# A change to a kernel

A Trainium2 kernel in raw Bass. Each change is traced through the code before it is run; then its result is given, and at the end why.

## The inputs

From the reference program:

~~~python
kernel_name = 'mk_adaln_d1_jaxref_r8_395dfc'
_drawn_inputs = setup_inputs
def setup_inputs(seed: int=0):
    np.random.seed(seed)
    _w = jnp.asarray
    def _L0_attn_setup():
        import jax, jax.numpy as jnp
        import numpy as np
        HEADS = 16
        KV_HEADS = 4
        DIM_HEAD = 64
        SCALE = DIM_HEAD ** (-0.5)
        def _rotate_half(x):
            x1, x2 = jnp.split(x, 2, axis=-1)
            return jnp.concatenate((-x2, x1), axis=-1)
        def _rope_freqs(n, d):
            inv_freq = 1.0 / 10000.0 ** (jnp.arange(0, d, 2, dtype=jnp.float32) / d)
            freqs = jnp.einsum('i,j->ij', jnp.arange(n, dtype=jnp.float32), inv_freq)
            return jnp.concatenate((freqs, freqs), axis=-1)
        key = jax.random.key(seed)
        ks = jax.random.split(key, 4)
        b, n, dim = (2, 256, 128)
        inner = HEADS * DIM_HEAD
        s = dim ** (-0.5)
        return {'x': jax.random.normal(ks[0], (b, n, dim), jnp.float32), 'Wq': jax.random.normal(ks[1], (dim, inner), jnp.float32) * s, 'Wkv': jax.random.normal(ks[2], (dim, DIM_HEAD * KV_HEADS * 2), jnp.float32) * s, 'Wo': jax.random.normal(ks[3], (inner, dim), jnp.float32) * s, 'bo': jnp.zeros((dim,), jnp.float32)}
    _L0_attn_in = _L0_attn_setup()
    def _L0_ffn_setup():
        import jax, jax.numpy as jnp
        import numpy as np
        def _binarize(w):
            alpha = jax.lax.stop_gradient(jnp.mean(jnp.abs(w), axis=1, keepdims=True))
            bw = alpha * jnp.sign(w)
            return w + jax.lax.stop_gradient(bw - w)
        key = jax.random.key(seed)
        k1, k2, k3, k4, k5 = jax.random.split(key, 5)
        D, H = (128, 512)
        x = jax.random.normal(k1, (64, 196, D), dtype=jnp.float32)
        w1 = jax.random.normal(k2, (H, D), dtype=jnp.float32) * 0.02
        b1 = jax.random.normal(k3, (H,), dtype=jnp.float32) * 0.02
        w2 = jax.random.normal(k4, (D, H), dtype=jnp.float32) * 0.02
        b2 = jax.random.normal(k5, (D,), dtype=jnp.float32) * 0.02
        return {'x': x, 'w1': w1, 'b1': b1, 'w2': w2, 'b2': b2}
    _L0_ffn_in = _L0_ffn_setup()
    _L0_c = _w((lambda *s: np.random.randn(*s).astype(np.float32) * 0.05)(16, 128))
    _L0_wmod = _w((lambda *s: np.random.randn(*s).astype(np.float32) * 0.05)(128, 6 * 128) * 128 ** (-0.5))
    _d = {'L0_attn_x': _L0_attn_in['x'], 'L0_attn_Wq': _L0_attn_in['Wq'], 'L0_attn_Wkv': _L0_attn_in['Wkv'], 'L0_attn_Wo': _L0_attn_in['Wo'], 'L0_attn_bo': _L0_attn_in['bo'], 'L0_ffn_w1': _L0_ffn_in['w1'], 'L0_ffn_b1': _L0_ffn_in['b1'], 'L0_ffn_w2': _L0_ffn_in['w2'], 'L0_ffn_b2': _L0_ffn_in['b2'], 'L0_c': _L0_c, 'L0_wmod': _L0_wmod}
    _x0 = _d['L0_attn_x']
    _d['L0_attn_x'] = jax.random.normal(jax.random.fold_in(jax.random.key(seed), 1), (16, 256, 128), dtype=_x0.dtype)
    del _x0
    return _d
def setup_inputs(seed=0):
    import zlib
    import numpy as np
    out = dict(_drawn_inputs(seed))
    spreads = {'L0_attn_bo': (0.0, 0.325)}
    factors = {'L0_ffn_w1': 6.708, 'L0_ffn_b1': 8.0, 'L0_ffn_w2': 6.502, 'L0_ffn_b2': 8.0}
    for name, (base, spread) in spreads.items():
        noise = np.random.default_rng([zlib.crc32(name.encode()), seed]).standard_normal(out[name].shape)
        drawn = base * np.exp(spread * noise) if base else spread * noise
        out[name] = jnp.asarray(drawn.astype(out[name].dtype))
    for name, factor in factors.items():
        out[name] = (out[name] * factor).astype(out[name].dtype)
    return out
~~~

## The kernel

This version passes the check below. Parts that the changes do not touch are left out, as marked.

~~~python
from contextlib import ExitStack
import numpy as np
import concourse.bass as bass
from concourse import mybir
F32 = mybir.dt.float32
F32R = mybir.dt.float32r
ALU = mybir.AluOpType
ACT = mybir.ActivationFunctionType
AX = mybir.AxisListType
P = 128
B, N, D = 16, 256, 128
C = N // P
HEADS, KV, DH = 16, 4, 64
GROUP = HEADS // KV
INNER = HEADS * DH
PAIRS = HEADS // 2
QK = HEADS + KV
WIDE = (HEADS + 2 * KV) * DH
FF = 512
KF = FF // P
SCALE = DH ** -0.5
EPS = 1e-5
UNITS = [
# ... lines 24 to 32 left out
ALL_UNITS = [(slot, u) for slot, units in enumerate(UNITS) for u in units]
LATE_UNITS = ([("qt", s) for s in range(4, PAIRS)] + [("s", h) for h in range(4, HEADS)] + [("mT", q) for q in range(1, 4)]
              + [("bc", s) for s in range(4)])
OUT_UNITS = [("bc", s) for s in range(4, PAIRS)] + [("yT", 0), ("yT", 1), ("zT", 0)]
QKV_ORDER = [(0, 2), (1, 2), (0, 0), (1, 0), (0, 1), (1, 1)]
# ... lines 38 to 48 left out
    return banks
UNIT_BANK = unit_banks()
TAIL_BANK = {u: (u[1] % 2 if u[0] == "bc" else int(u[0] == "zT")) for u in OUT_UNITS}
STATISTICS_AT, NORMALISE_AT, RECIPROCALS_AT = 4, 6, (5, 2)
SIGNS_AT = 4
SPLIT_PAIRS = (1, 3, 4, 5, 7)
WORK = [("un",), ("scores", 0), ("scores", 1), ("pv", 0), ("pv", 1), ("pv", 2), ("pv", 3)]
class Step:
    def __init__(self, t, odd, **holds):
        self.t, self.odd, self.holds = t, odd, holds
        self.number = 2 * t + odd if isinstance(t, int) else None
    def __getattr__(self, name):
        return self.holds.get(name, False)
    def count(self, per, more, batch=0):
        return self.t * (2 * per) + (per * (self.odd + batch) + more)
    def batch(self, ahead):
        return self.t * 2 + (self.odd + ahead)
    def par(self, ahead):
        return (self.odd + ahead) % 2
def attention_steps(eng, body):
    body(Step(-1, 1, prep=True, norm=True))
    body(Step(0, 0, attn=True, prep=True, norm=True))
    with eng.Fori(0, B // 2 - 2) as t:
        body(Step(t, 1, attn=True, prep=True, out=True, norm=True))
        body(Step(t, 2, attn=True, prep=True, out=True, norm=True))
    body(Step(B // 2 - 2, 1, attn=True, prep=True, out=True, norm=True))
    body(Step(B // 2 - 2, 2, attn=True, prep=True, out=True, norm=True))
    body(Step(B // 2 - 1, 1, attn=True, out=True))
    body(Step(B // 2, 0, out=True, tail=True))
def mlp_steps(eng, body, first=False):
    def mlp_step(t, odd):
        n = 2 * t + odd
        body(Step(t, odd, norm=n < B - 2, mod=-1 <= n < B - 1, ff1=0 <= n < B, ff2=1 <= n <= B, store=n >= 2))
    if first:
        mlp_step(-1, 0)
        mlp_step(-1, 1)
        mlp_step(0, 0)
        return
    for n in range(1, 4):
        mlp_step(n // 2, n % 2)
    with eng.Fori(2, B // 2 - 1) as t:
        for odd in range(2):
            body(Step(t, odd, norm=True, mod=True, ff1=True, ff2=True, store=True))
    for n in range(B - 2, B + 2):
        mlp_step(n // 2, n % 2)
def has(st, u):
    return st.out if u in OUT_UNITS else st.attn if u in LATE_UNITS else st.prep
def ahead(u):
    return -1 if u in OUT_UNITS else 0 if u in LATE_UNITS else 1
def units(st, slot):
    return [(k, u) for k, (s, u) in enumerate(ALL_UNITS) if s == slot and has(st, u)]
def slot_order(st, s):
    held = {"scores": st.attn, "pv": st.attn if s >= 1 else st.out, "un": st.attn if s >= 2 else st.out}
    rest, order = units(st, s), []
    for w in WORK:
        if held[w[0]]:
            order.append((None, w))
            if rest and w[0] in ("scores", "pv"):
                order.append(rest.pop(0))
    return order + rest
# ... lines 109 to 112 left out
def nth_unit(st, place):
    mine = sum(has(st, u) for _, u in ALL_UNITS[:place + 1])
    every, late, out = len(ALL_UNITS), len(LATE_UNITS), len(OUT_UNITS)
    first = every - out - late
    if st.number == -1:
        return mine
    if st.number == 0:
        return first + mine
    if st.tail:
        return first + (every - out) + (B - 2) * every + late + out + mine
    return st.count(every, first + (every - out) - every + mine)
def bank(st, place):
    return TAIL_BANK[ALL_UNITS[place][1]] if st.tail else UNIT_BANK[place]
def last_in_bank(st, place):
    for k in range(place - 1, -1, -1):
        if has(st, ALL_UNITS[k][1]) and bank(st, k) == bank(st, place):
            return ALL_UNITS[k][1], 0
    if st.number == -1:
        return None
    before = Step(0, 0, prep=not st.tail, attn=st.number != 0, out=st.number != 0)
    for k in range(len(ALL_UNITS) - 1, -1, -1):
        if UNIT_BANK[k] == bank(st, place) and has(before, ALL_UNITS[k][1]):
            assert st.tail or ALL_UNITS[k][1] not in OUT_UNITS
            return ALL_UNITS[k][1], 1
def adaln_layer(nc, x, wq, wkv, wo, bo, w1, b1, w2, b2, c, wmod, cos, sin, out):
    ctx = ExitStack()
    with ctx:
        def sb(name, shape, dt=F32):
            return ctx.enter_context(nc.sbuf_tensor(name, shape, dt))
        def sem(name):
            return ctx.enter_context(nc.semaphore(name))
        ident = sb("ident", [P, P])
# ... lines 145 to 161 left out
        mod = sb("mod", [P, 6, B])
# ... lines 163 to 165 left out
        gb_alpha = sb("gb_alpha", [P, B])
        gb_b2 = sb("gb_b2", [P, B])
        stats = sb("stats", [P, C, 6])
# ... lines 169 to 173 left out
        h_t = sb("h_t", [P, N])
        h_hi = [sb(f"h_hi{i}", [P, N], F32R) for i in range(2)]
        h_lo = [sb(f"h_lo{i}", [P, N], F32R) for i in range(2)]
        rot_a = [sb(f"rot_a{i}", [P, 8, DH]) for i in range(2)]
# ... lines 178 to 185 left out
        q_hilo = [sb(f"q_hilo{i}", [P, HEADS, N], F32R) for i in range(2)]
        q_him = [sb(f"q_him{i}", [DH + 1, 4, N], F32R) for i in range(2)]
        neg_max_t = [sb(f"neg_max_t{i}", [4 * C, P], F32R) for i in range(2)]
        probs = [sb(f"probs{i}", [P, C, 2, N]) for i in range(2)]
        probs_hi = [sb(f"probs_hi{i}", [P, C, 2, N], F32R) for i in range(2)]
        probs_lo = [sb(f"probs_lo{i}", [P, C, 2, N], F32R) for i in range(2)]
# ... lines 192 to 199 left out
        z_sb = sb("z_sb", [P, N])
        s1t = sb("s1t", [P, KF, P], F32R)
        start_sb = probs[1][:, :, :, :].rearrange("p c h i -> p (c h i)")
        wmod_sb, c_sb, c_silu = start_sb[:, 0:6 * D], start_sb[0:B, 6 * D:7 * D], start_sb[0:B, 7 * D:8 * D]
        sign1 = probs[0][:, 0, :, :].rearrange("p h (k d) -> p (h k) d", k=2)
        sign2 = probs[0][:, 1, :, :].rearrange("p h i -> p (h i)")
        s2t = w_all[:, 0:FF].rearrange("p (k f) -> p k f", k=KF)
        g_sb, g_hi, g_lo = ([part[i][:, :, :, :].rearrange("p c h i -> p (c h) i") for i in range(2)]
                            for part in (probs, probs_hi, probs_lo))
        s2r = q_hilo[0][:, 0:2, :].rearrange("p a (b d) -> p (a b) d", b=2)
        neg_max = [w_all[:, 2 * FF + i * P:2 * FF + (i + 1) * P] for i in range(4)]
        y_sb = [w_all[:, FF + i * C * D:FF + (i + 1) * C * D].rearrange("p (c d) -> p c d", c=C) for i in range(2)]
        def banks(name, n):
            return [ctx.enter_context(nc.psum_tensor(f"{name}{i}", [P, 512], F32)) for i in range(n)]
        score_ps, o_ps, unit_ps = banks("score_ps", 2), banks("o_ps", 2), banks("unit_ps", 4)
        mlp_xt_ps, mlp_zt_ps, ff1_ps = score_ps[0], score_ps[1], [unit_ps[2:4], unit_ps[0:2]]
        x0_in, x_in, wq_in, wo_in, rope_in = sem("x0_in"), sem("x_in"), sem("wq_in"), sem("wo_in"), sem("rope_in")
        c_in, wmod_in, ffw_in, bias_in = sem("c_in"), sem("wmod_in"), sem("ffw_in"), sem("bias_in")
        consts_ready, ident_zero, ident_ready = sem("consts_ready"), sem("ident_zero"), sem("ident_ready")
# ... lines 219 to 234 left out
        scores_full, probs_ready, pv_done = sem("scores_full"), sem("probs_ready"), sem("pv_done")
        pool_lo_ready = sem("pool_lo_ready")
        o_un_ready, recip_ready, recip_hi_ready, recip_lo_ready, o_t_ready = (
            sem("o_un_ready"), sem("recip_ready"), sem("recip_hi_ready"), sem("recip_lo_ready"), sem("o_t_ready"))
        sums_in = [sem(f"sums_in{i}") for i in range(2)]
        recip_in = [sem(f"recip_in{i}") for i in range(2)]
        z_ready, x2_ready = sem("z_ready"), sem("x2_ready")
        mlp_xt_full, mlp_h_ready, mlp_h_hi_ready, mlp_h_lo_ready = (
            sem("mlp_xt_full"), sem("mlp_h_ready"), sem("mlp_h_hi_ready"), sem("mlp_h_lo_ready"))
        ff1_done, gelu_done, ff2_done, mlp_z_ready, mlp_zt_full, y_ready = (
            sem("ff1_done"), sem("gelu_done"), sem("ff2_done"), sem("mlp_z_ready"), sem("mlp_zt_full"), sem("y_ready"))
        s2r_ready, g_hi_ready, pool_g_lo_ready, dve_g_lo_ready = (
            sem("s2r_ready"), sem("g_hi_ready"), sem("pool_g_lo_ready"), sem("dve_g_lo_ready"))
        y_out = [sem(f"y_out{i}") for i in range(2)]
        block = ctx.enter_context(nc.Block())
        @block.sync
# ... lines 251 to 284 left out
            def step(st):
                if st.attn:
                    maxima(st, 1, 0)
                if st.out:
                    gather_sums(st, 1, -1)
                if st.attn:
                    high_parts(st, 2, 0)
                if st.out:
                    spread_reciprocals(st, 1, -1)
                if st.attn:
                    maxima(st, 2, 0)
                    high_parts(st, 3, 0)
                    maxima(st, 3, 0)
                    gather_sums(st, 0, 0)
                    spread_reciprocals(st, 0, 0)
                if st.prep:
                    high_parts(st, 0, 1)
                    maxima(st, 0, 1)
                    high_parts(st, 1, 1)
# ... lines 304 to 312 left out
        def _(pool):
            pool.memset(ident[:, :], 0.0).then_inc(ident_zero, 1)
            pool.memset(minus_half[:, :], -0.5).then_inc(consts_ready, 1)
            pool.wait_ge(ident_zero, 1)
            pool.affine_select(out=ident[:, :], in_=ident[:, :], compare_op=ALU.not_equal, fill=1.0,
                               base=0, pattern=[[-1, P]], channel_multiplier=1).then_inc(ident_ready, 1)
            for i in range(2):
                pool.memset(v_hi[i][:, :, :, DH:DH + 1].bitcast(F32), 1.0)
                pool.memset(v_whole[i][:, :, :, DH:DH + 1], 1.0)
                pool.memset(v_lo[i][:, :, :, DH:DH + 1].bitcast(F32), 0.0).then_inc(consts_ready, 1)
            def rsqrt(done):
                pool.wait_ge(ln_var, done)
                pool.tensor_tensor(rstd[:, :], var_eps[:, :], minus_half[:, :], ALU.pow).then_inc(ln_rstd, 1)
            pool.wait_ge(consts_ready, 5)
            def rotation(st, ch, n, part):
                k, heads = QKV_ORDER.index((ch, n)), 4 if n == 2 else 8
                total = rot_sum[k % 2][:, 0:heads, :]
                high, low = (qk_rot[:, ch, 8 * n:8 * n + heads, i, :] for i in range(2))
                if part == 0:
                    pool.wait_ge(rot_parts, st.count(6, k + 1, 1))
                    if st.number != -1 or k >= 2:
                        pool.wait_ge(rot_ready, st.count(6, k - 1, 1))
                    pool.tensor_tensor(total, rot_a[k % 2][:, 0:heads, :], rot_b[k % 2][:, 0:heads, :],
                                       ALU.add).then_inc(rot_summed, 1)
                if part == 1:
                    pool.wait_ge(rot_high, st.count(6, k + 1, 1))
                    pool.tensor_tensor(low, total, high.bitcast(F32), ALU.subtract).then_inc(rot_ready, 1)
            def step(st):
                for s in range(PAIRS):
                    if st.norm and s == STATISTICS_AT + 1:
                        rsqrt(st.count(1, 1, 2))
                    for place, w in slot_order(st, s):
                        if w == ("scores", 1) and s in SPLIT_PAIRS:
                            for jc in range(C):
                                pool.wait_ge(probs_ready, st.count(16, 2 * s + jc + 1))
                                pool.tensor_tensor(probs_lo[s % 2][:, jc, :, :], probs[s % 2][:, jc, :, :],
                                                   probs_hi[s % 2][:, jc, :, :].bitcast(F32),
                                                   ALU.subtract).then_inc(pool_lo_ready, 1)
                        if w[0] == "qkv":
                            rotation(st, *w[1:], 0)
                            k = QKV_ORDER.index(w[1:])
                            if not st.attn and 1 <= k <= 3:
                                rotation(st, *QKV_ORDER[k - 1], 1)
                        if w == ("scores", 1):
                            for w in rotated(st, s, False):
                                rotation(st, *w, 1)
                    for w in rotated(st, s, True):
                        if QKV_ORDER.index(w) >= 3:
                            rotation(st, *w, 1)
            rsqrt(1)
            attention_steps(pool, step)
            def mlp_step(st):
                if st.norm and st.number != -2:
                    rsqrt(st.count(1, B + 1, 2))
                if st.ff2:
                    pool.wait_ge(g_hi_ready, st.count(1, 1, -1))
                    pool.tensor_tensor(g_lo[st.par(-1)][:, 0:3, :], g_sb[st.par(-1)][:, 0:3, :],
                                       g_hi[st.par(-1)][:, 0:3, :].bitcast(F32), ALU.subtract).then_inc(pool_g_lo_ready, 1)
            mlp_steps(pool, mlp_step, first=True)
            mlp_steps(pool, mlp_step)
        @block.scalar
        def _(act):
            act.wait_ge(c_in, 16)
# ... lines 376 to 381 left out
            act.wait_ge(ident_ready, 1)
            act.activation(ident_r[:, :], ident[:, :], ACT.Copy).then_inc(ident_r_ready, 1)
            def unit(st, place, u):
                kind, ps, par = u[0], unit_ps[bank(st, place)], st.par(ahead(u))
                if kind in ("s", "zT", "bc") or (kind == "qkv" and u[2] != 2) or u == ("yT", 0):
                    return
                act.wait_ge(unit_full, nth_unit(st, place))
# ... lines 389 to 423 left out
            def signs():
                for half in range(2):
                    act.activation(select[32 * half:32 * half + 32, :, :],
                                   ident[0:32, 0:PAIRS].unsqueeze(2).broadcast_to([32, PAIRS, DH]), ACT.Copy).then_inc(select_ready, 1)
                act.wait_ge(mod_steps, 8)
                act.wait_ge(ffw_in, 32)
                act.activation(sign1[:, :, :], w1_sb[:, :, :], ACT.Sign).then_inc(signs_ready, 1)
                act.activation(sign2[:, :], w2_sb[:, :], ACT.Sign).then_inc(signs_ready, 1)
                act.wait_ge(sign_ps, 1)
                act.activation(s1t[:, :, :], score_ps[0][:, :].rearrange("p (k f) -> p k f", k=KF), ACT.Copy).then_inc(signs_t_ready, 1)
                act.activation(s2t[:, :, :], score_ps[1][:, :].rearrange("p (k f) -> p k f", k=KF), ACT.Copy).then_inc(signs_t_ready, 1)
            def mlp_step(st):
                if st.number == -2:
                    act.activation(s2r[:, :, :], s2t[:, :, :], ACT.Copy).then_inc(s2r_ready, 1)
                if st.number == 0:
                    act.wait_ge(alpha_ready, 1)
                if st.mod:
                    b = st.batch(1)
                    act.wait_ge(mlp_xt_full, st.count(1, 1, 1))
                    if st.number != -1:
                        act.wait_ge(mlp_h_lo_ready, st.count(1, 0, 1))
                    act.activation(h_t[:, :], mlp_xt_ps[:, 0:N], ACT.Identity, scale=mod[:, 4, bass.ds(b, 1)],
                                   bias=mod[:, 3, bass.ds(b, 1)]).then_inc(mlp_h_ready, 1)
                if st.store:
                    b, par = st.batch(-2), st.par(0)
                    act.wait_ge(ff2_done, st.count(1, 1, -2))
                    act.activation(z_sb[:, :], o_ps[par][:, 0:N], ACT.Identity, scale=gb_alpha[:, bass.ds(b, 1)],
                                   bias=gb_b2[:, bass.ds(b, 1)]).then_inc(mlp_z_ready, 1)
                if st.ff1:
                    act.wait_ge(ff1_done, st.count(1, 1))
                    for k in range(KF):
                        act.activation(g_sb[st.par(0)][:, k, :], ff1_ps[st.par(0)][k // 2][:, (k % 2) * N:(k % 2) * N + N],
                                       ACT.Gelu, scale=alpha1[:, k:k + 1], bias=b1_sb[:, k:k + 1]).then_inc(gelu_done, 1)
            def step(st):
                for s in range(PAIRS):
                    for place, w in slot_order(st, s):
                        if place is not None:
                            unit(st, place, w)
                        elif w[0] == "scores":
                            jc = w[1]
                            act.wait_ge(scores_full, st.count(16, 2 * s + jc + 1))
                            ins = act.activation(probs[s % 2][:, jc, :, :].rearrange("p h i -> p (h i)"),
                                                 score_ps[jc][:, :], ACT.Exp, scale=SCALE)
                            if s in SPLIT_PAIRS:
                                ins = act.activation(probs_hi[s % 2][:, jc, :, :].rearrange("p h i -> p (h i)"),
                                                     score_ps[jc][:, :], ACT.Exp, scale=SCALE)
                            ins.then_inc(probs_ready, 1)
                        elif w[0] == "un":
                            act.wait_ge(pv_done, st.count(8, s - 1))
                            act.activation(o_un[:, (s - 2) % 8, :, :].rearrange("p h i -> p (h i)"), o_ps[s % 2][0:DH + 1, :],
                                           ACT.Copy).then_inc(o_un_ready, 1)
                        if w == ("scores", 1):
                            for w in rotated(st, s, False):
                                rotation_high(st, *w)
                    for w in rotated(st, s, True):
                        rotation_high(st, *w)
                    if st.number == -1 and s == SIGNS_AT:
                        signs()
                    if st.tail and s == 1:
                        mlp_steps(act, mlp_step, first=True)
            attention_steps(act, step)
            mlp_steps(act, mlp_step)
        @block.vector
        def _(dve):
            def row(b, ch):
                return xa[:, bass.ds(b, 1), ch, :].rearrange("p b d -> p (b d)")
            def statistics(done, b):
                for ch in range(C):
                    ins = dve.bn_stats(stats[:, ch, :], row(b, ch))
                ins.then_inc(ln_stats, 1)
                dve.wait_ge(ln_stats, done)
                dve.memset(pause[:, :], 0.0)
                for ch in range(C):
                    ins = dve.bn_aggr(mean_var[:, ch, :], stats[:, ch, :])
                ins.then_inc(ln_aggr, 1)
                dve.wait_ge(ln_aggr, done)
                dve.tensor_scalar(var_eps[:, :], mean_var[:, :, 1], EPS, None, ALU.add).then_inc(ln_var, 1)
            def normalise_tokens(done, b):
                dve.wait_ge(ln_rstd, done)
                for ch in range(C):
                    ins = dve.tensor_scalar(xn[:, ch, :], row(b, ch), mean_var[:, ch, 0:1], rstd[:, ch:ch + 1],
                                            ALU.subtract, ALU.mult)
                ins.then_inc(ln_out, 1)
# ... lines 507 to 527 left out
                ins = dve.tensor_scalar(mod[:, k, :], mod[:, k, :], 1.0, None, ALU.add)
            ins.then_inc(mod_shifts, 1)
            def unit(st, place, u):
                kind, ps, par = u[0], unit_ps[bank(st, place)], st.par(ahead(u))
                if kind in ("kt", "qt", "mT", "yT"):
                    return
                dve.wait_ge(unit_full, nth_unit(st, place))
# ... lines 535 to 571 left out
            def reciprocals(st, half, batch):
                dve.wait_ge(sums_in[half], st.count(16, 16, batch))
                dve.reciprocal(recip[:, :], sums[:, :]).then_inc(recip_ready, 1)
                dve.wait_ge(recip_ready, st.count(2, half + 1, batch))
                dve.tensor_copy(recip_hi[:, :], recip[:, :]).then_inc(recip_hi_ready, 1)
                dve.wait_ge(recip_hi_ready, st.count(2, half + 1, batch))
                dve.tensor_tensor(recip_lo[:, :], recip[:, :], recip_hi[:, :].bitcast(F32),
                                  ALU.subtract).then_inc(recip_lo_ready, 1)
# ... lines 580 to 599 left out
                dve.tensor_scalar(gb_alpha[:, :], mod[:, 5, :], alpha2[:, 0:1], 1.0 / FF, ALU.mult, ALU.mult).then_inc(alpha_ready, 1)
            def mlp_step(st):
                if st.norm and st.number != -2:
                    statistics(st.count(1, B + 1, 2), st.batch(2))
                if st.ff2:
                    dve.wait_ge(gelu_done, st.count(KF, 0))
                    dve.tensor_copy(g_hi[st.par(-1)][:, :, :], g_sb[st.par(-1)][:, :, :]).then_inc(g_hi_ready, 1)
                if st.mod:
                    dve.wait_ge(mlp_h_ready, st.count(1, 1, 1))
                    dve.tensor_copy(h_hi[st.par(1)][:, :], h_t[:, :]).then_inc(mlp_h_hi_ready, 1)
                    dve.wait_ge(mlp_h_hi_ready, st.count(1, 1, 1))
                    dve.tensor_tensor(h_lo[st.par(1)][:, :], h_t[:, :], h_hi[st.par(1)][:, :].bitcast(F32),
                                      ALU.subtract).then_inc(mlp_h_lo_ready, 1)
                if st.norm and st.number != -2:
                    dve.wait_ge(mlp_xt_full, st.count(1, 0, 2))
                    normalise_tokens(st.count(1, B + 1, 2), st.batch(2))
                if st.ff2:
                    dve.wait_ge(g_hi_ready, st.count(1, 1, -1))
                    dve.tensor_tensor(g_lo[st.par(-1)][:, 3, :], g_sb[st.par(-1)][:, 3, :],
                                      g_hi[st.par(-1)][:, 3, :].bitcast(F32), ALU.subtract).then_inc(dve_g_lo_ready, 1)
                if st.store:
                    b, par = st.batch(-2), st.par(0)
                    dve.wait_ge(mlp_zt_full, st.count(1, 1, -2))
                    if st.number not in (2, 3):
                        dve.wait_ge(y_out[par], st.t * 16 + -16)
                    dve.tensor_tensor(y_sb[par][:, :, :], mlp_zt_ps[:, 0:N].rearrange("p (c d) -> p c d", c=C),
                                      xa[:, bass.ds(b, 1), :, :].rearrange("p b c d -> p (b c) d"),
                                      ALU.add).then_inc(y_ready, 1)
            def step(st):
                for s in range(PAIRS):
                    if st.norm and s == STATISTICS_AT:
                        if st.number == -1:
                            dve.wait_ge(x_in, 48)
                        statistics(st.count(1, 1, 2), 0 if st.number == B - 2 else st.batch(2))
                    if st.norm and s == NORMALISE_AT:
                        normalise_tokens(st.count(1, 1, 2), 0 if st.number == B - 2 else st.batch(2))
                    if st.out and s == RECIPROCALS_AT[1]:
                        reciprocals(st, 1, -1)
                    if st.attn and s == RECIPROCALS_AT[0]:
                        reciprocals(st, 0, 0)
                    for place, w in slot_order(st, s):
                        if place is not None:
                            unit(st, place, w)
                    if st.number == -1 and s == SIGNS_AT:
                        gates()
                        alphas()
                    if st.tail and s == 1:
                        mlp_steps(dve, mlp_step, first=True)
            dve.wait_ge(rope_in, 32)
            attention_steps(dve, step)
            mlp_steps(dve, mlp_step)
        @block.tensor
        def _(pe):
            pe.wait_ge(ident_ready, 1)
# ... lines 654 to 678 left out
                if kind == "zT":
                    pe.wait_ge(x2_ready, st.count(1, 1, of))
            def unit(st, place, u):
                kind, ps, par = u[0], unit_ps[bank(st, place)], st.par(ahead(u))
                before = last_in_bank(st, place)
                if before and u != ("yT", 1):
                    wait_for_reader(st, *before)
                if kind == "xT":
                    pe.wait_ge(ln_out, st.count(1, 1, 1))
# ... lines 688 to 782 left out
            def signs():
                pe.wait_ge(signs_ready, 2)
                for k in range(KF):
                    pe.transpose(score_ps[0][:, k * P:(k + 1) * P], sign1[:, k, :], ident[:, :])
                for k in range(KF):
                    ins = pe.transpose(score_ps[1][:, k * P:(k + 1) * P], sign2[:, k * P:(k + 1) * P], ident[:, :])
                ins.then_inc(sign_ps, 1)
            def mlp_step(st):
                if st.number == -2:
                    pe.wait_ge(probs_ready, 2 * B * PAIRS)
                if st.number == 0:
                    pe.wait_ge(q_ready, 8 * B)
                    pe.wait_ge(max_ready, 16 * B)
                    pe.wait_ge(max_t_ready, 4 * B)
                    pe.wait_ge(o_t_ready, 8 * B - 4)
                    pe.wait_ge(x2_ready, B - 1)
                if st.number == 1:
                    pe.wait_ge(x2_ready, B)
                    pe.wait_ge(o_un_ready, B * PAIRS)
                if st.ff1:
                    pe.wait_ge(mlp_h_lo_ready, st.count(1, 1))
                    if st.number not in (0, 1):
                        pe.wait_ge(gelu_done, st.count(KF, 0, -1))
                    for k in range(KF):
                        into = ff1_ps[st.par(0)][k // 2][:, (k % 2) * N:(k % 2) * N + N]
                        pe.matmul(into, s1t[:, k, :], h_hi[st.par(0)][:, :], start=True, stop=False)
                        ins = pe.matmul(into, s1t[:, k, :], h_lo[st.par(0)][:, :], start=False, stop=True)
                    ins.then_inc(ff1_done, 1)
                if st.store:
                    pe.wait_ge(mlp_z_ready, st.count(1, 1, -2))
                    if st.number != 2:
                        pe.wait_ge(y_ready, st.count(1, 0, -2))
                    for ch in range(C):
                        ins = pe.transpose(mlp_zt_ps[:, ch * P:(ch + 1) * P], z_sb[:, ch * P:(ch + 1) * P], ident[:, :])
                    ins.then_inc(mlp_zt_full, 1)
                if st.norm:
                    pe.wait_ge(ln_out, st.count(1, B + 1, 2))
                    if st.number != -2:
                        pe.wait_ge(mlp_h_ready, st.count(1, 0, 2))
                    for ch in range(C):
                        ins = pe.transpose(mlp_xt_ps[:, ch * P:(ch + 1) * P], xn[:, ch, :], ident[:, :])
                    ins.then_inc(mlp_xt_full, 1)
                if st.ff2:
                    if st.number == 1:
                        pe.wait_ge(s2r_ready, 1)
                    if st.number not in (1, 2):
                        pe.wait_ge(mlp_z_ready, st.count(1, 0, -2))
                    for part, g in enumerate((g_hi, g_lo)):
                        if part == 0:
                            pe.wait_ge(g_hi_ready, st.count(1, 1, -1))
                        else:
                            pe.wait_ge(pool_g_lo_ready, st.count(1, 1, -1))
                            pe.wait_ge(dve_g_lo_ready, st.count(1, 1, -1))
                        for k in range(KF):
                            ins = pe.matmul(o_ps[st.par(-1)][:, 0:N], s2r[:, k, :], g[st.par(-1)][:, k, :],
                                            start=(part, k) == (0, 0), stop=(part, k) == (1, KF - 1))
                    ins.then_inc(ff2_done, 1)
            def step(st):
                if st.number == 0:
                    pe.wait_ge(consts_ready, 5)
                    pe.wait_ge(select_ready, 3)
                    pe.wait_ge(wo_in, 16)
                    pe.wait_ge(signs_t_ready, 2)
                for s in range(PAIRS):
                    for place, w in slot_order(st, s):
                        if place is not None:
                            unit(st, place, w)
                        elif w[0] == "scores":
                            scores(st, s, w[1])
                        elif w[0] == "pv":
                            product_with_v(st, s, w[1])
                    if st.number == -1 and s == SIGNS_AT:
                        signs()
                    if st.tail and s == 1:
                        mlp_steps(pe, mlp_step, first=True)
            attention_steps(pe, step)
            mlp_steps(pe, mlp_step)
_ORDER = ["L0_attn_x", "L0_attn_Wq", "L0_attn_Wkv", "L0_attn_Wo", "L0_attn_bo", "L0_ffn_w1", "L0_ffn_b1",
          "L0_ffn_w2", "L0_ffn_b2", "L0_c", "L0_wmod"]
def rotary_tables():
# ... lines 863 to 866 left out
def kernel(**inputs):
# ... lines 868 to 873 left out
    args = [nc.dram_tensor(name, a.shape, F32, kind="ExternalInput").ap() for name, a in arrays.items()]
    out = nc.dram_tensor("out_x", (B, N, D), F32, kind="ExternalOutput").ap()
# ... lines 876 to 879 left out
~~~

## The check

Each version is built for the chip and then run in the instruction-level simulator with its race detector on. The run must end, and the outputs must be finite and agree with the reference within bounds. A version can fail by a data race, a semaphore race, a deadlock, NaN or inf, wrong values, a read of memory that it has not written, or a refusal by the build. The simulator fills memory that was never written with NaN and refuses most reads of bytes that still belong to an earlier tile.

## Change 1, to the kernel above

~~~diff
--- before.py
+++ after.py
@@ -49,6 +49,8 @@
     return banks
 UNIT_BANK = unit_banks()
 TAIL_BANK = {u: (u[1] % 2 if u[0] == "bc" else int(u[0] == "zT")) for u in OUT_UNITS}
+TAIL_SLOTS, TAIL_RECIPROCALS_AT = 10, 3
+TAIL_AT = {("bc", 4): 5, ("bc", 5): 5, ("bc", 6): 6, ("bc", 7): 6, ("yT", 0): 7, ("yT", 1): 8, ("zT", 0): 9}
 STATISTICS_AT, NORMALISE_AT, RECIPROCALS_AT = 4, 6, (5, 2)
 SIGNS_AT = 4
 SPLIT_PAIRS = (1, 3, 4, 5, 7)
@@ -75,28 +77,22 @@
     body(Step(B // 2 - 2, 2, attn=True, prep=True, out=True, norm=True))
     body(Step(B // 2 - 1, 1, attn=True, out=True))
     body(Step(B // 2, 0, out=True, tail=True))
-def mlp_steps(eng, body, first=False):
-    def mlp_step(t, odd):
-        n = 2 * t + odd
-        body(Step(t, odd, norm=n < B - 2, mod=-1 <= n < B - 1, ff1=0 <= n < B, ff2=1 <= n <= B, store=n >= 2))
-    if first:
-        mlp_step(-1, 0)
-        mlp_step(-1, 1)
-        mlp_step(0, 0)
-        return
-    for n in range(1, 4):
-        mlp_step(n // 2, n % 2)
-    with eng.Fori(2, B // 2 - 1) as t:
-        for odd in range(2):
-            body(Step(t, odd, norm=True, mod=True, ff1=True, ff2=True, store=True))
-    for n in range(B - 2, B + 2):
-        mlp_step(n // 2, n % 2)
+def mlp_step_at(n):
+    return Step(n // 2, n % 2, stats=n < B - 3, norm=n < B - 2, mod=-1 <= n < B - 1, ff1=0 <= n < B, ff2=1 <= n <= B,
+                store=n >= 2)
+def mlp_steps_beside_tail(s, body):
+    for n in ((-2, -1) if s == 0 else (s - 1,)):
+        body(mlp_step_at(n))
+def mlp_steps(body):
+    for n in range(TAIL_SLOTS - 1, B + 2):
+        body(mlp_step_at(n))
 def has(st, u):
     return st.out if u in OUT_UNITS else st.attn if u in LATE_UNITS else st.prep
 def ahead(u):
     return -1 if u in OUT_UNITS else 0 if u in LATE_UNITS else 1
 def units(st, slot):
-    return [(k, u) for k, (s, u) in enumerate(ALL_UNITS) if s == slot and has(st, u)]
+    return [(k, u) for k, (s, u) in enumerate(ALL_UNITS)
+            if has(st, u) and (TAIL_AT[u] if st.tail else s) == slot]
 def slot_order(st, s):
     held = {"scores": st.attn, "pv": st.attn if s >= 1 else st.out, "un": st.attn if s >= 2 else st.out}
     rest, order = units(st, s), []
@@ -127,12 +123,12 @@
     for k in range(place - 1, -1, -1):
         if has(st, ALL_UNITS[k][1]) and bank(st, k) == bank(st, place):
             return ALL_UNITS[k][1], 0
-    if st.number == -1:
+    if st.number == -1 or st.tail:
         return None
     before = Step(0, 0, prep=not st.tail, attn=st.number != 0, out=st.number != 0)
     for k in range(len(ALL_UNITS) - 1, -1, -1):
         if UNIT_BANK[k] == bank(st, place) and has(before, ALL_UNITS[k][1]):
-            assert st.tail or ALL_UNITS[k][1] not in OUT_UNITS
+            assert ALL_UNITS[k][1] not in OUT_UNITS
             return ALL_UNITS[k][1], 1
 def adaln_layer(nc, x, wq, wkv, wo, bo, w1, b1, w2, b2, c, wmod, cos, sin, out):
     ctx = ExitStack()
@@ -204,15 +200,15 @@
         sign1 = probs[0][:, 0, :, :].rearrange("p h (k d) -> p (h k) d", k=2)
         sign2 = probs[0][:, 1, :, :].rearrange("p h i -> p (h i)")
         s2t = w_all[:, 0:FF].rearrange("p (k f) -> p k f", k=KF)
-        g_sb, g_hi, g_lo = ([part[i][:, :, :, :].rearrange("p c h i -> p (c h) i") for i in range(2)]
-                            for part in (probs, probs_hi, probs_lo))
-        s2r = q_hilo[0][:, 0:2, :].rearrange("p a (b d) -> p (a b) d", b=2)
+        g_sb = [probs[i][:, :, :, :].rearrange("p c h i -> p (c h) i") for i in range(2)]
+        z_mlp = rot_a[0][:, 0:4, :].rearrange("p h d -> p (h d)")
         neg_max = [w_all[:, 2 * FF + i * P:2 * FF + (i + 1) * P] for i in range(4)]
         y_sb = [w_all[:, FF + i * C * D:FF + (i + 1) * C * D].rearrange("p (c d) -> p c d", c=C) for i in range(2)]
         def banks(name, n):
             return [ctx.enter_context(nc.psum_tensor(f"{name}{i}", [P, 512], F32)) for i in range(n)]
         score_ps, o_ps, unit_ps = banks("score_ps", 2), banks("o_ps", 2), banks("unit_ps", 4)
-        mlp_xt_ps, mlp_zt_ps, ff1_ps = score_ps[0], score_ps[1], [unit_ps[2:4], unit_ps[0:2]]
+        mlp_xt_ps, mlp_zt_ps, ff1_ps = score_ps[0][:, 0:N], score_ps[0][:, N:2 * N], [unit_ps[2:4], unit_ps[0:2]]
+        ff2_ps, tail_ps = [o_ps[0][:, 0:N], o_ps[0][:, N:2 * N]], [score_ps[1], o_ps[1]]
         x0_in, x_in, wq_in, wo_in, rope_in = sem("x0_in"), sem("x_in"), sem("wq_in"), sem("wo_in"), sem("rope_in")
         c_in, wmod_in, ffw_in, bias_in = sem("c_in"), sem("wmod_in"), sem("ffw_in"), sem("bias_in")
         consts_ready, ident_zero, ident_ready = sem("consts_ready"), sem("ident_zero"), sem("ident_ready")
@@ -243,8 +239,6 @@
             sem("mlp_xt_full"), sem("mlp_h_ready"), sem("mlp_h_hi_ready"), sem("mlp_h_lo_ready"))
         ff1_done, gelu_done, ff2_done, mlp_z_ready, mlp_zt_full, y_ready = (
             sem("ff1_done"), sem("gelu_done"), sem("ff2_done"), sem("mlp_z_ready"), sem("mlp_zt_full"), sem("y_ready"))
-        s2r_ready, g_hi_ready, pool_g_lo_ready, dve_g_lo_ready = (
-            sem("s2r_ready"), sem("g_hi_ready"), sem("pool_g_lo_ready"), sem("dve_g_lo_ready"))
         y_out = [sem(f"y_out{i}") for i in range(2)]
         block = ctx.enter_context(nc.Block())
         @block.sync
@@ -338,7 +332,7 @@
                     pool.wait_ge(rot_high, st.count(6, k + 1, 1))
                     pool.tensor_tensor(low, total, high.bitcast(F32), ALU.subtract).then_inc(rot_ready, 1)
             def step(st):
-                for s in range(PAIRS):
+                for s in range(TAIL_SLOTS if st.tail else PAIRS):
                     if st.norm and s == STATISTICS_AT + 1:
                         rsqrt(st.count(1, 1, 2))
                     for place, w in slot_order(st, s):
@@ -362,14 +356,11 @@
             rsqrt(1)
             attention_steps(pool, step)
             def mlp_step(st):
-                if st.norm and st.number != -2:
-                    rsqrt(st.count(1, B + 1, 2))
-                if st.ff2:
-                    pool.wait_ge(g_hi_ready, st.count(1, 1, -1))
-                    pool.tensor_tensor(g_lo[st.par(-1)][:, 0:3, :], g_sb[st.par(-1)][:, 0:3, :],
-                                       g_hi[st.par(-1)][:, 0:3, :].bitcast(F32), ALU.subtract).then_inc(pool_g_lo_ready, 1)
-            mlp_steps(pool, mlp_step, first=True)
-            mlp_steps(pool, mlp_step)
+                if st.stats:
+                    rsqrt(st.count(1, B + 1, 3))
+            for s in range(TAIL_SLOTS):
+                mlp_steps_beside_tail(s, mlp_step)
+            mlp_steps(mlp_step)
         @block.scalar
         def _(act):
             act.wait_ge(c_in, 16)
@@ -382,7 +373,7 @@
             act.wait_ge(ident_ready, 1)
             act.activation(ident_r[:, :], ident[:, :], ACT.Copy).then_inc(ident_r_ready, 1)
             def unit(st, place, u):
-                kind, ps, par = u[0], unit_ps[bank(st, place)], st.par(ahead(u))
+                kind, ps, par = u[0], (tail_ps if st.tail else unit_ps)[bank(st, place)], st.par(ahead(u))
                 if kind in ("s", "zT", "bc") or (kind == "qkv" and u[2] != 2) or u == ("yT", 0):
                     return
                 act.wait_ge(unit_full, nth_unit(st, place))
@@ -433,8 +424,6 @@
                 act.activation(s1t[:, :, :], score_ps[0][:, :].rearrange("p (k f) -> p k f", k=KF), ACT.Copy).then_inc(signs_t_ready, 1)
                 act.activation(s2t[:, :, :], score_ps[1][:, :].rearrange("p (k f) -> p k f", k=KF), ACT.Copy).then_inc(signs_t_ready, 1)
             def mlp_step(st):
-                if st.number == -2:
-                    act.activation(s2r[:, :, :], s2t[:, :, :], ACT.Copy).then_inc(s2r_ready, 1)
                 if st.number == 0:
                     act.wait_ge(alpha_ready, 1)
                 if st.mod:
@@ -442,12 +431,12 @@
                     act.wait_ge(mlp_xt_full, st.count(1, 1, 1))
                     if st.number != -1:
                         act.wait_ge(mlp_h_lo_ready, st.count(1, 0, 1))
-                    act.activation(h_t[:, :], mlp_xt_ps[:, 0:N], ACT.Identity, scale=mod[:, 4, bass.ds(b, 1)],
+                    act.activation(h_t[:, :], mlp_xt_ps, ACT.Identity, scale=mod[:, 4, bass.ds(b, 1)],
                                    bias=mod[:, 3, bass.ds(b, 1)]).then_inc(mlp_h_ready, 1)
                 if st.store:
                     b, par = st.batch(-2), st.par(0)
                     act.wait_ge(ff2_done, st.count(1, 1, -2))
-                    act.activation(z_sb[:, :], o_ps[par][:, 0:N], ACT.Identity, scale=gb_alpha[:, bass.ds(b, 1)],
+                    act.activation(z_mlp, ff2_ps[par], ACT.Identity, scale=gb_alpha[:, bass.ds(b, 1)],
                                    bias=gb_b2[:, bass.ds(b, 1)]).then_inc(mlp_z_ready, 1)
                 if st.ff1:
                     act.wait_ge(ff1_done, st.count(1, 1))
@@ -455,7 +444,7 @@
                         act.activation(g_sb[st.par(0)][:, k, :], ff1_ps[st.par(0)][k // 2][:, (k % 2) * N:(k % 2) * N + N],
                                        ACT.Gelu, scale=alpha1[:, k:k + 1], bias=b1_sb[:, k:k + 1]).then_inc(gelu_done, 1)
             def step(st):
-                for s in range(PAIRS):
+                for s in range(TAIL_SLOTS if st.tail else PAIRS):
                     for place, w in slot_order(st, s):
                         if place is not None:
                             unit(st, place, w)
@@ -479,10 +468,10 @@
                         rotation_high(st, *w)
                     if st.number == -1 and s == SIGNS_AT:
                         signs()
-                    if st.tail and s == 1:
-                        mlp_steps(act, mlp_step, first=True)
+                    if st.tail:
+                        mlp_steps_beside_tail(s, mlp_step)
             attention_steps(act, step)
-            mlp_steps(act, mlp_step)
+            mlp_steps(mlp_step)
         @block.vector
         def _(dve):
             def row(b, ch):
@@ -528,7 +517,7 @@
                 ins = dve.tensor_scalar(mod[:, k, :], mod[:, k, :], 1.0, None, ALU.add)
             ins.then_inc(mod_shifts, 1)
             def unit(st, place, u):
-                kind, ps, par = u[0], unit_ps[bank(st, place)], st.par(ahead(u))
+                kind, ps, par = u[0], (tail_ps if st.tail else unit_ps)[bank(st, place)], st.par(ahead(u))
                 if kind in ("kt", "qt", "mT", "yT"):
                     return
                 dve.wait_ge(unit_full, nth_unit(st, place))
@@ -600,40 +589,35 @@
                 dve.tensor_scalar(gb_alpha[:, :], mod[:, 5, :], alpha2[:, 0:1], 1.0 / FF, ALU.mult, ALU.mult).then_inc(alpha_ready, 1)
             def mlp_step(st):
                 if st.norm and st.number != -2:
-                    statistics(st.count(1, B + 1, 2), st.batch(2))
-                if st.ff2:
-                    dve.wait_ge(gelu_done, st.count(KF, 0))
-                    dve.tensor_copy(g_hi[st.par(-1)][:, :, :], g_sb[st.par(-1)][:, :, :]).then_inc(g_hi_ready, 1)
+                    dve.wait_ge(mlp_xt_full, st.count(1, 0, 2))
+                    normalise_tokens(st.count(1, B + 1, 2), st.batch(2))
                 if st.mod:
                     dve.wait_ge(mlp_h_ready, st.count(1, 1, 1))
+                    if st.ff1 and st.number != 0:
+                        dve.wait_ge(ff1_done, st.count(1, 0))
                     dve.tensor_copy(h_hi[st.par(1)][:, :], h_t[:, :]).then_inc(mlp_h_hi_ready, 1)
                     dve.wait_ge(mlp_h_hi_ready, st.count(1, 1, 1))
                     dve.tensor_tensor(h_lo[st.par(1)][:, :], h_t[:, :], h_hi[st.par(1)][:, :].bitcast(F32),
                                       ALU.subtract).then_inc(mlp_h_lo_ready, 1)
-                if st.norm and st.number != -2:
-                    dve.wait_ge(mlp_xt_full, st.count(1, 0, 2))
-                    normalise_tokens(st.count(1, B + 1, 2), st.batch(2))
-                if st.ff2:
-                    dve.wait_ge(g_hi_ready, st.count(1, 1, -1))
-                    dve.tensor_tensor(g_lo[st.par(-1)][:, 3, :], g_sb[st.par(-1)][:, 3, :],
-                                      g_hi[st.par(-1)][:, 3, :].bitcast(F32), ALU.subtract).then_inc(dve_g_lo_ready, 1)
+                if st.stats:
+                    statistics(st.count(1, B + 1, 3), st.batch(3))
                 if st.store:
                     b, par = st.batch(-2), st.par(0)
                     dve.wait_ge(mlp_zt_full, st.count(1, 1, -2))
                     if st.number not in (2, 3):
                         dve.wait_ge(y_out[par], st.t * 16 + -16)
-                    dve.tensor_tensor(y_sb[par][:, :, :], mlp_zt_ps[:, 0:N].rearrange("p (c d) -> p c d", c=C),
+                    dve.tensor_tensor(y_sb[par][:, :, :], mlp_zt_ps.rearrange("p (c d) -> p c d", c=C),
                                       xa[:, bass.ds(b, 1), :, :].rearrange("p b c d -> p (b c) d"),
                                       ALU.add).then_inc(y_ready, 1)
             def step(st):
-                for s in range(PAIRS):
+                for s in range(TAIL_SLOTS if st.tail else PAIRS):
                     if st.norm and s == STATISTICS_AT:
                         if st.number == -1:
                             dve.wait_ge(x_in, 48)
                         statistics(st.count(1, 1, 2), 0 if st.number == B - 2 else st.batch(2))
                     if st.norm and s == NORMALISE_AT:
                         normalise_tokens(st.count(1, 1, 2), 0 if st.number == B - 2 else st.batch(2))
-                    if st.out and s == RECIPROCALS_AT[1]:
+                    if st.out and s == (TAIL_RECIPROCALS_AT if st.tail else RECIPROCALS_AT[1]):
                         reciprocals(st, 1, -1)
                     if st.attn and s == RECIPROCALS_AT[0]:
                         reciprocals(st, 0, 0)
@@ -643,11 +627,11 @@
                     if st.number == -1 and s == SIGNS_AT:
                         gates()
                         alphas()
-                    if st.tail and s == 1:
-                        mlp_steps(dve, mlp_step, first=True)
+                    if st.tail:
+                        mlp_steps_beside_tail(s, mlp_step)
             dve.wait_ge(rope_in, 32)
             attention_steps(dve, step)
-            mlp_steps(dve, mlp_step)
+            mlp_steps(mlp_step)
         @block.tensor
         def _(pe):
             pe.wait_ge(ident_ready, 1)
@@ -679,8 +663,12 @@
                 if kind == "zT":
                     pe.wait_ge(x2_ready, st.count(1, 1, of))
             def unit(st, place, u):
-                kind, ps, par = u[0], unit_ps[bank(st, place)], st.par(ahead(u))
+                kind, ps, par = u[0], (tail_ps if st.tail else unit_ps)[bank(st, place)], st.par(ahead(u))
                 before = last_in_bank(st, place)
+                if st.tail and u == ("bc", PAIRS // 2):
+                    pe.wait_ge(probs_ready, 2 * B * PAIRS)
+                if st.tail and u == ("bc", PAIRS // 2 + 1):
+                    pe.wait_ge(o_un_ready, B * PAIRS)
                 if before and u != ("yT", 1):
                     wait_for_reader(st, *before)
                 if kind == "xT":
@@ -797,8 +785,7 @@
                     pe.wait_ge(o_t_ready, 8 * B - 4)
                     pe.wait_ge(x2_ready, B - 1)
                 if st.number == 1:
-                    pe.wait_ge(x2_ready, B)
-                    pe.wait_ge(o_un_ready, B * PAIRS)
+                    pe.wait_ge(o_un_ready, B * PAIRS - 1)
                 if st.ff1:
                     pe.wait_ge(mlp_h_lo_ready, st.count(1, 1))
                     if st.number not in (0, 1):
@@ -813,7 +800,7 @@
                     if st.number != 2:
                         pe.wait_ge(y_ready, st.count(1, 0, -2))
                     for ch in range(C):
-                        ins = pe.transpose(mlp_zt_ps[:, ch * P:(ch + 1) * P], z_sb[:, ch * P:(ch + 1) * P], ident[:, :])
+                        ins = pe.transpose(mlp_zt_ps[:, ch * P:(ch + 1) * P], z_mlp[:, ch * P:(ch + 1) * P], ident[:, :])
                     ins.then_inc(mlp_zt_full, 1)
                 if st.norm:
                     pe.wait_ge(ln_out, st.count(1, B + 1, 2))
@@ -823,19 +810,11 @@
                         ins = pe.transpose(mlp_xt_ps[:, ch * P:(ch + 1) * P], xn[:, ch, :], ident[:, :])
                     ins.then_inc(mlp_xt_full, 1)
                 if st.ff2:
-                    if st.number == 1:
-                        pe.wait_ge(s2r_ready, 1)
+                    pe.wait_ge(gelu_done, st.count(KF, 0))
                     if st.number not in (1, 2):
                         pe.wait_ge(mlp_z_ready, st.count(1, 0, -2))
-                    for part, g in enumerate((g_hi, g_lo)):
-                        if part == 0:
-                            pe.wait_ge(g_hi_ready, st.count(1, 1, -1))
-                        else:
-                            pe.wait_ge(pool_g_lo_ready, st.count(1, 1, -1))
-                            pe.wait_ge(dve_g_lo_ready, st.count(1, 1, -1))
-                        for k in range(KF):
-                            ins = pe.matmul(o_ps[st.par(-1)][:, 0:N], s2r[:, k, :], g[st.par(-1)][:, k, :],
-                                            start=(part, k) == (0, 0), stop=(part, k) == (1, KF - 1))
+                    for k in range(KF):
+                        ins = pe.matmul(ff2_ps[st.par(-1)], s2t[:, k, :], g_sb[st.par(-1)][:, k, :], start=k == 0, stop=k == KF - 1)
                     ins.then_inc(ff2_done, 1)
             def step(st):
                 if st.number == 0:
@@ -843,7 +822,7 @@
                     pe.wait_ge(select_ready, 3)
                     pe.wait_ge(wo_in, 16)
                     pe.wait_ge(signs_t_ready, 2)
-                for s in range(PAIRS):
+                for s in range(TAIL_SLOTS if st.tail else PAIRS):
                     for place, w in slot_order(st, s):
                         if place is not None:
                             unit(st, place, w)
@@ -853,10 +832,10 @@
                             product_with_v(st, s, w[1])
                     if st.number == -1 and s == SIGNS_AT:
                         signs()
-                    if st.tail and s == 1:
-                        mlp_steps(pe, mlp_step, first=True)
+                    if st.tail:
+                        mlp_steps_beside_tail(s, mlp_step)
             attention_steps(pe, step)
-            mlp_steps(pe, mlp_step)
+            mlp_steps(mlp_step)
 _ORDER = ["L0_attn_x", "L0_attn_Wq", "L0_attn_Wkv", "L0_attn_Wo", "L0_attn_bo", "L0_ffn_w1", "L0_ffn_b1",
           "L0_ffn_w2", "L0_ffn_b2", "L0_c", "L0_wmod"]
 def rotary_tables():
~~~

### Trace

1. Hunks in order.
   - New constants `TAIL_SLOTS` 10, `TAIL_RECIPROCALS_AT` 3 and `TAIL_AT`.
   - The MLP schedule becomes `mlp_step_at`, `mlp_steps_beside_tail` and `mlp_steps`, with no device loop. `units` places tail units by `TAIL_AT`.
   - `last_in_bank` returns None at a tail bank's first use.
   - `g_hi`, `g_lo` and `s2r` go; `z_mlp` is a view of `rot_a[0]`.
   - `mlp_xt_ps` and `mlp_zt_ps` become halves of `score_ps[0]`, `ff2_ps` the halves of `o_ps[0]`, `tail_ps` is `score_ps[1]` and `o_ps[1]`.
   - Four semaphores go.
   - Pool: rsqrt under `stats`, no low part. Scalar: `z_mlp`, `ff2_ps`, no `s2r` copy. Vector: normalise first, a new `ff1_done` wait, statistics one batch further ahead, no g split. Tensor: probs/o_un waits for the tail banks, `o_un_ready` 127 at step 1, a single fp32 ff2 group.

2. Schedule coverage. Slot 0 gives n = -2 and -1, slot 1 gives 0, slot 9 gives 8, and `range(9, 18)` gives 9 to 17. Every engine gets -2..17 once. The sync program's store loop is left out, so nothing is claimed for it. All `t` are integers here, and `st.t * 16 + -16` at n=4 is 16, one finished store of that parity.

3. Statistics counts. `count(1, B + 1, 3)` is n+20: 18 at n=-2, 32 at n=12. Attention ends at 17 (`count(1, 1, 2)` at 14). Normalise waits n+19: 18 at n=-1, 32 at n=13. Batches are n+3 for statistics and n+2 for normalise, so `mean_var` made at n-1 is used at n, before the next statistics overwrites it. Pool writes `rstd` only after `ln_var` n+20, whose producer follows that normalise on Vector, a strict FIFO. Batch 15 is read at n=12; its residual is written at slot 9 (n=8). This closes.

4. Are the tail banks free? `score_ps[1]` is first used by `("bc", 4)` behind `probs_ready` 256, the last Exp. `o_ps[1]` is first used by `("bc", 5)` behind `o_un_ready` 128. Scalar's two tail `un` copies wait `pv_done` 127 and 128 and read `o_ps[0]`, then `o_ps[1]`. ff2 at n=1 writes `o_ps[0]` behind `o_un_ready` 127, which is the slot 0 copy. The banks `unit_ps` are no longer used by the tail, so ff1 at n=1 needs only the attention readers covered by the n=0 waits, `x2_ready` 15 among them. The body of `unit` and `wait_for_reader` are partly left out.

5. Is there a cycle in the tail? Reciprocals sit in Vector slot 3, after Scalar's slot 1 copy; bc4 is in slot 5; yT 0 in slot 7 comes after bc7 in slot 6; yT 1 is in 8, zT in 9. Each producer's slot is no later than its consumer's and precedes that slot's MLP step. `gather_sums` and `spread_reciprocals` are left out. From printed lines no cycle appears.

6. ff2. `gelu_done` `count(KF, 0)` is 4n: 4 at n=1, 64 at n=16, the gelus of steps 0..n-1. `s2t` is written by Scalar before `signs_t_ready` 2, waited at number 0. It occupies `w_all` columns 0..511, while `y_sb` takes 512..1023 and `neg_max` 1024..1535, so nothing printed overwrites it. `g_sb` is F32; the declaration of `w_all` is left out, though the removed copy into an F32R tile suggests F32. Gelu at n overwrites the parity read by ff2 at n-1; Scalar has waited `ff2_done` n-1 in its store part, for n≥2. That closes the reuse.

7. Do the halves of `o_ps[0]` collide? At step n Scalar reads the ff2 result of batch n-2 while Tensor may write batch n-1 into the other half. Tensor's printed ff2 wait asks only for `mlp_z_ready` n-2. However, its store part in the same step has already waited `count(1, 1, -2)` = n-1, so that Scalar read is complete. The start flag clears the whole bank's bits per the Trainium skill's PSUM page, but the groups follow each other, so no partial sum is lost.

8. `z_mlp`: Scalar's next write waits `ff2_done` of the step whose `zt` transposes preceded it on Tensor; matmuls complete in order. The old rotation use ended with number 14. `h_hi[par(1)]` at n≥1 waits `ff1_done` ≥ n, the ff1 of n-1 which read that parity. Both close.

9. Do the halves of `score_ps[0]` collide? Writes of `mlp_zt_ps` at n: `mlp_z_ready` n-1 comes from Scalar after its `mlp_xt_ps` read of step n, and `y_ready` n-2 covers Vector's previous read. Those writes are ordered against both readers.

10. Next the `mlp_xt_ps` write in the same Tensor step. Take n=4. Tensor transposes z into columns 256..511, raising `mlp_zt_full` to 3, then waits `ln_out` ≥ 23 and `mlp_h_ready` ≥ 6, then transposes `xn` into columns 0..255 of the same bank. Vector at n=4 runs normalise first (`ln_out` 23), then `h_hi`, `h_lo`, statistics, and only then `wait_ge(mlp_zt_full, 3)` and the add that reads columns 256..511. `ln_out` 23 is raised before that add, and `mlp_h_ready` 6 is Scalar's. No wait of Tensor asks for `y_ready` 3 until the next step's store part, where `count(1, 0, -2)` at n=5 is 3.

11. So Tensor's write of `xt` and Vector's read of `zt` at n=4 have no order in either direction. The same holds for each n from 2 to 13. The old code kept them in `score_ps[0]` and `score_ps[1]`. The Trainium skill's PSUM page says a TensorE write and a VectorE read in one bank and quadrant collide even on disjoint columns, and that guards must go by bank. All 128 partitions are touched by both.

12. A second pair: Scalar's step n+1 read of `mlp_xt_ps` waits `mlp_xt_full` n+3, which does not include the add of step n. Two readers then meet in the bank, which the same page also counts as a collision.

13. Weighing: semaphore counts, slot order and data reuse closed on printed lines, and no printed wait lacks its increment. What stays open is bank `score_ps[0]`, first at n=2 in slot 3, on which Tensor's `xt` transposes and Vector's add are unordered. The bytes are disjoint, so only bank-level checking reports it, and the check names bank conflicts. The forecast is a PSUM bank conflict.

Verdict before the run: it fails with a data race (chance of passing: 24 in 100).

### Result

The version failed with a data race.

~~~text
PsumBankConflict: PSUM bank conflict (core 0): DVE READ(score_ps0) and the earlier PE WRITE(score_ps0) both use PSUM bank 0, partitions 0-31, and nothing orders them: the earlier instruction is PE instruction #3073 and engine DVE is only synchronized with PE instructions through #3071.
Prior Instruction I-5327 :  PE Matmult out=[dt.float32@score_ps0_set+128:[[512, 128], [1, 128]]] in=[dt.float32@ident_set:[[128, 128], [1, 128]], dt.float32@xn_set+128:[[256, 128], [1, 128]]] start_tensor_calc=True stop_tensor_calc=True is_transpose=True tile_size=(128, 128) tile_position=(0, 0)  update:S[mlp_xt_full]++1
Current Instruction I-2924 : DVE TensorTensor wait:S[mlp_zt_full]>=1 out=[dt.float32@w_all_set+512:[[1536, 128], [1, 256]]] in=[dt.float32@score_ps0_set+256:[[512, 128], [1, 256]], dt.float32@xa_set:[[4096, 128], [1, 256]]] op=AluOpType.add  update:S[y_ready]++1
~~~

## Trying a fix

Steps 10, 11 and 13 found this fault. `I-2924`, waiting `mlp_zt_full` 1, is Vector's add at n=2; `I-5327`, PE #3073, is that step's second `xn` transpose, and Vector knows PE only through #3071. Tensor's `xt` write needs `y_ready` n-1; that also orders step 12's readers.

~~~diff
--- before.py
+++ after.py
@@ -807,4 +807,6 @@
                     if st.number != -2:
                         pe.wait_ge(mlp_h_ready, st.count(1, 0, 2))
+                    if st.store:
+                        pe.wait_ge(y_ready, st.count(1, 1, -2))
                     for ch in range(C):
                         ins = pe.transpose(mlp_xt_ps[:, ch * P:(ch + 1) * P], xn[:, ch, :], ident[:, :])
~~~

For n=2 to 13 the `xt` write follows the add, and Scalar's next read follows `mlp_xt_full`, hence the add too. The awaited add needs `zt` of n but only `xt` and `ff1` of n-1, so no printed cycle appears; the next store part already asked for that count. Left-out store and tail lines remain the risk, since the run stopped at n=2 and later steps are unproven. Passing is likely. Chance of passing: 84 in 100.

The patched version passed the check.

The run confirms that ordering the `xt` write behind the add suffices in the simulator; the patched version was not run on a chip. The patch cures the fault and keeps both halves in `score_ps[0]`. It gives up the overlap of Vector's add with that step's `xt` transposes and with the ff2 matmuls queued behind them, for n=2 to 13.

## Why change 1 failed

The rule is the one on the Trainium skill's PSUM page: two engines that touch one bank and quadrant must be ordered, whichever columns they use. Before the change the two buffers lay in `score_ps[0]` and `score_ps[1]`, so this pair needed no wait.

On a chip. Whenever the two overlap, the page records `PSUM_COLLISION`, status 1004 and wrong read data, disjoint columns included. That overlap was not run.

The trace in hindsight. Steps 10 and 11 decided it, and step 13 places the first case rightly at n=2 in slot 3. One clause of step 13 is false: the check as printed does not name bank conflicts. It lists a data race, and the bank conflict was reported under that heading.

Step 12's pair stands in the failing code but was not reported. In the patched version `mlp_xt_full` carries the order, because Tensor raises it after its wait for the add.

Steps 2, 4, 5 and 6 touched left-out lines (the store loop, the body of `unit`, `wait_for_reader`, the gathers, the declaration of `w_all`). The patched version left those lines as they were and passed. The failing run's message prints `dt.float32@w_all_set`, which agrees with the F32 that step 6 suspected; it does not settle the other lines.

To carry over. When a change packs two PSUM buffers into different columns of one bank in the same 32-partition quadrant, check each engine's write or read of one buffer against the other engines' accesses to the other, because disjoint columns do not prevent a collision.
